# A change to a kernel

A Trainium2 kernel in raw Bass. Each change is traced through the code before it is run; then its result is given, and at the end why.

## The inputs

From the reference program:

~~~python
kernel_name = 'mk_perceiver_d1_seqx_r8_81eca4'
~~~

The reference program's inputs, by name, type and shape:

~~~text
x: float32 [1, 64, 128]
ctx_768: float32 [1, 6272, 96]
L0_xattn_Wq: float32 [128, 1024]
L0_xattn_Wk: float32 [96, 1024]
L0_xattn_Wv: float32 [96, 1024]
L0_xattn_Wout: float32 [1024, 128]
L0_xattn_bout: float32 [128]
L0_attn_Wq: float32 [128, 128]
L0_attn_Wk: float32 [128, 128]
L0_attn_Wv: float32 [128, 128]
L0_attn_Wo: float32 [128, 128]
L0_attn_qn_w: float32 [8]
L0_attn_kn_w: float32 [8]
L0_ffn_Wg: float32 [128, 8]
L0_ffn_W1: float32 [8, 128, 512]
L0_ffn_b1: float32 [8, 512]
L0_ffn_W2: float32 [8, 512, 128]
L0_ffn_b2: float32 [8, 128]
L0_ffn_Ws1: float32 [128, 512]
L0_ffn_bs1: float32 [512]
L0_ffn_Ws2: float32 [512, 128]
L0_ffn_bs2: float32 [128]
~~~

## The kernel

This version passes the check below. Parts that the changes do not touch are left out, as marked.

~~~python
from contextlib import ExitStack
import concourse.bass as bass
from concourse import mybir
F32 = mybir.dt.float32
F32R = mybir.dt.float32r
BF16 = mybir.dt.bfloat16
U32 = mybir.dt.uint32
ALU = mybir.AluOpType
ACT = mybir.ActivationFunctionType
AX = mybir.AxisListType
TOK, DM = 64, 128
KEYS, CD = 6272, 96
XH, XD = 8, 128
Q = XH * TOK
QB = Q // 128
TILE = 128
TPC = 7
CHUNK = TPC * TILE
NCH = KEYS // CHUNK
SPANS = [(0,)] + [(c, c + 1) for c in range(1, NCH, 2)]
NSP = len(SPANS)
R32, RHI, RLO = 3, 4, 3
HALF = CHUNK // 2
XSCALE = 1.5 * XD ** -0.5
SH, SD = 16, 8
NE, FF = 8, 512
FC = FF // 128
EPB = 2
# ... lines 29 to 39 stand in the diff
            return ctx.enter_context(nc.sbuf_tensor(name, shape, dt))
        def pb(name, shape, dt=F32):
            return ctx.enter_context(nc.psum_tensor(name, shape, dt))
        def sem(name):
            return ctx.enter_context(nc.semaphore(name))
        x_sb = sb("x_sb", [TOK, DM])
        xb = sb("xb", [2 * TOK, DM])
        warm = sb("warm", [128, 512], BF16)
        bout_b = sb("bout_b", [TOK, DM])
# ... lines 49 to 56 stand in the diff
        Bm = sb("Bm", [CD + 1, XH, DM + 1])
        ctx32 = [sb(f"ctx32_{p}", [CD, CHUNK]) for p in range(R32)]
        ctx_hi = [sb(f"ctx_hi_{p}", [CD + 1, CHUNK], F32R) for p in range(RHI)]
        ctx_lo = [sb(f"ctx_lo_{p}", [CD, CHUNK], F32R) for p in range(RLO)]
        val32 = [sb(f"val32_{p}", [128, TPC, CD + 1]) for p in range(2)]
        val_hi = [sb(f"val_hi_{p}", [128, TPC, CD + 1], F32R) for p in range(2)]
        val_lo = [sb(f"val_lo_{p}", [128, TPC, CD + 1], F32R) for p in range(2)]
        q_hi = [sb(f"q_hi_{p}", [CD + 1, Q], F32R) for p in range(2)]
        q_lo = sb("q_lo", [CD, Q], F32R)
        mx = [sb(f"mx_{p}", [128, QB]) for p in range(2)]
        m_run = [sb(f"m_run_{p}", [128, QB], F32R) for p in range(2)]
# ... lines 68 to 79 left out
        xnT = sb("xnT", [DM, 2 * TOK])
        xr = [sb(f"xr_{i}", [2 * TOK, DM]) for i in range(4)]
        x1 = sb("x1", [TOK, DM])
        rs_x = sb("rs_x", [2 * TOK, XH // 2])
# ... lines 84 to 93 left out
        qm = sb("qm", [128, 2, TOK])
        km = sb("km", [128, 8, TOK])
        vm = sb("vm", [128, 8, 17])
        smax = sb("smax", [128, 8])
        sd = sb("sd", [128, 8, TOK])
        pe_ = sb("pe_", [128, 8, TOK])
        pT = sb("pT", [128, 4, 128])
        rsum = sb("rsum", [128, 8])
        ao = sb("ao", [128, 8, 8])
# ... lines 103 to 109 stand in the diff
        sel_sb = sb("sel_sb", [8, 8 * TOK])
        halves = sb("halves", [TOK, 128])
        nlm = sb("nlm", [TOK, 1])
        le = sb("le", [TOK, NE])
        ls = sb("ls", [TOK, 1])
        lr = sb("lr", [TOK, 1])
        pr = sb("pr", [TOK, NE])
# ... lines 117 to 119 left out
        wsum = sb("wsum", [TOK, 1])
        wr = sb("wr", [TOK, 1])
        w2v = sb("w2v", [TOK, 2])
        c1 = sb("c1", [TOK, NE])
        c2 = sb("c2", [TOK, NE])
        cw = sb("cw", [TOK, NE + 1])
        cwd = sb("cwd", [TOK, NE, TOK])
# ... lines 127 to 135 stand in the diff
        PO = pb("PO", [128, 2, 512])
# ... lines 137 to 147 stand in the diff
        s_cv = [sem(f"val_{p}_loaded") for p in range(2)]
        s_ones = sem("constants_set")
        s_dz = sem("vector_constants_set")
        s_idr = sem("ident_rounded")
        s_ve = sem("variance_ready")
        s_pow = sem("inverse_root_ready")
        s_xn = sem("normed_ready")
        s_xnT_ps = sem("normed_transposed")
        s_xnT = sem("normed_T_ready")
# ... lines 157 to 175 left out
        s_ex = sem("probs_ready")
# ... lines 177 to 188 left out
        s_x1 = sem("x1_copied")
# ... lines 190 to 196 left out
        s_km = sem("k_masked")
        s_vm = sem("v_masked")
        s_ss = sem("self_scores_ready")
        s_sd = sem("self_scores_shifted")
        s_sp = sem("self_probs_ready")
        s_pt = sem("self_probs_transposed")
        s_ptc = sem("self_probs_T_ready")
# ... lines 204 to 219 left out
        s_th = sem("tanh_ready")
        s_hs = sem("silu_ready")
# ... lines 222 to 225 left out
        ident = cst[:, C_ID:C_ID + 128]
        block = ctx.enter_context(nc.Block())
        max_blocks, broadcast_after = {}, {}
        for s, span in enumerate(SPANS[:-1]):
            after = SPANS[s + 1]
            todo = [(c, b) for c in after for b in range(QB)]
            slots = [(span[0], t) for t in (0, 1, 2, 3, 3, 4, 5, 5)] if len(span) == 1 else \
                [(span[0], t) for t in (1, 2, 3, 4)] + [(span[1], t) for t in (0, 1, 2, 3)]
# ... lines 234 to 245 stand in the diff
            sp.dma_start(wo_x[:, :, :], wout).then_inc(s_wv, 16)
            sp.dma_start(val32[0][:, :, 0:CD], ctx_n[0]).then_inc(s_cv[0], 16)
            sp.dma_start(ctx32[1][:, :], ctx_t[:, 1, :]).then_inc(s_ct[1], 16)
            sp.dma_start(ctx32[2][:, :], ctx_t[:, 2, :]).then_inc(s_ct[2], 16)
            sp.dma_start(val32[1][:, :, 0:CD], ctx_n[1]).then_inc(s_cv[1], 16)
            sp.dma_start(wqkv_sb[:, :], wqkv).then_inc(s_aw, 16)
            sp.dma_start(woT_sb[:, :, :], wo_t).then_inc(s_aw, 16)
            sp.dma_start(nw[:, :], norm_w).then_inc(s_aw, 16)
            sp.dma_start(wg_sb[:, :], wg).then_inc(s_fb, 16)
            sp.dma_start(b1_sb[:, 0:NB, :], b1_rows).then_inc(s_fb, 16)
            sp.dma_start(b1_sb[0:FC, NB, :], bs1_rows).then_inc(s_fb, 16)
            sp.dma_start(b2_sb[:, :], b2_rows).then_inc(s_fb, 16)
            sp.dma_start(sel_sb[:, :], sel8).then_inc(s_fb, 16)
            sp.dma_start(w2_sb[:, NE, :, :], ws2).then_inc(s_fw2, 16)
            def load_ctx(c):
                sp.wait_ge(s_hi, c - R32 + 1)
                sp.wait_ge(s_lo, c - R32 + 1)
                sp.dma_start(ctx32[c % R32][:, :], ctx_t[:, c, :]).then_inc(s_ct[c % R32], 16)
            def load_val(c):
# ... lines 265 to 279 stand in the diff
        @block.gpsimd
        def _(pool):
            fills = [(expo[:, :], -0.5), (Bm[:, :, :], 0.0), (Bm[CD:CD + 1, :, DM:DM + 1], 1.0), (halves[:, :], 0.5),
# ... lines 283 to 294 stand in the diff
                    pool.wait_ge(s_sc, TPC * (c - RLO + 1))
                pool.tensor_tensor(ctx_lo[c % RLO][:, :], ctx32[c % R32][:, :],
                                   ctx_hi[c % RHI][0:CD, :].bitcast(F32), ALU.subtract).then_inc(s_lo, 1)
            def low_values(c):
                pool.wait_ge(s_vh, c + 1)
                if c >= 2:
                    pool.wait_ge(s_pv, TPC * (c - 1))
                pool.tensor_tensor(val_lo[c % 2][:, :, :], val32[c % 2][:, :, :],
                                   val_hi[c % 2][:, :, :].bitcast(F32), ALU.subtract).then_inc(s_vl, 1)
            def max_change(s):
                pool.wait_ge(s_mb, s + 1)
                if s == 0:
                    pool.wait_ge(s_dz, 3)
                if s >= 1:
# ... lines 309 to 333 stand in the diff
                    act.wait_ge(s_pv, TPC * (c - 1))
                act.activation(val_hi[c % 2][:, :, :], val32[c % 2][:, :, :], ACT.Copy).then_inc(s_vh, 1)
            for j in range(2):
                act.wait_ge(s_A_ps, j + 1)
                act.activation(A[:, 4 * j:4 * j + 4, :], PS[:, j, 0:4 * CD].rearrange("p (h c) -> p h c", h=4),
                               ACT.Copy, scale=XSCALE).then_inc(s_A, 1)
            act.wait_ge(s_q_ps, 1)
            act.activation(q_hi[0][0:CD, :], PO[0:CD, 0, :], ACT.Copy).then_inc(s_qh, 1)
            act.wait_ge(s_qh, 1)
            act.activation(q_hi[1][0:CD, :], q_hi[0][0:CD, :].bitcast(F32), ACT.Copy).then_inc(s_qh, 1)
            act.wait_ge(s_ones, 6 + RHI + 2)
            high_values(0)
            for j in range(2):
                act.wait_ge(s_B_ps, j + 1)
                act.activation(Bm[0:CD, 4 * j:4 * j + 4, 0:DM], PS[0:CD, j, :].rearrange("p (h c) -> p h c", h=4),
                               ACT.Copy).then_inc(s_B, 1)
            def max_rows(s):
                act.wait_ge(s_bc, s + 1)
                if s >= 2:
                    act.wait_ge(s_sc, tiles_before[s - 1])
# ... lines 354 to 359 stand in the diff
                for t in range(TPC):
                    n = TPC * c + t
                    act.wait_ge(s_sc, n + 1)
                    if n >= 3:
                        act.wait_ge(s_pv, n - 2)
                    act.activation(p_hi[n % 3][:, :], PS[:, n % 2, :], ACT.Exp).then_inc(s_eh, 1)
# ... lines 366 to 380 stand in the diff
            act.wait_ge(s_qkv, 1)
            act.activation(sq[:, :], PO[0:TOK, 0, 0:2 * DM], ACT.Square).then_inc(s_sq, 1)
# ... lines 383 to 390 stand in the diff
            for n, b in enumerate([NB] + list(range(NB))):
# ... lines 392 to 398 stand in the diff
            def link(ins):
                steps[0] += 1
                ins.then_inc(s_dve, 1)
                dve.wait_ge(s_dve, steps[0])
            def layer_norm(n, src, copies):
                link(dve.bn_stats(st[:, :], src))
                link(dve.bn_aggr(mv[:, :], st[:, :]))
                dve.tensor_scalar(ve[:, :], mv[:, 1:2], LN_EPS, None, ALU.add).then_inc(s_ve, 1)
                dve.wait_ge(s_pow, n)
                dve.tensor_scalar(xn[:, :], src, mv[:, 0:1], rstd[:, 0:1], ALU.subtract,
                                  ALU.mult).then_inc(s_xn, 1)
                dve.wait_ge(s_xnT_ps, n)
                if copies == 2:
                    dve.tensor_copy(xnT[:, :].rearrange("p (a t) -> p a t", a=2),
# ... lines 413 to 418 stand in the diff
            dve.memset(acc[:, :], 0.0).then_inc(s_dz, 1)
            dve.memset(xb[TOK:2 * TOK, :], 0.0).then_inc(s_dz, 1)
            dve.wait_ge(s_x, 16)
            layer_norm(1, x_sb[:, :], 1)
            def high_part(c):
                dve.wait_ge(s_ct[c % R32], 16 * (c // R32 + 1))
                if c >= RHI:
                    dve.wait_ge(s_sc, TPC * (c - RHI + 1))
                dve.tensor_copy(ctx_hi[c % RHI][0:CD, :], ctx32[c % R32][:, :]).then_inc(s_hi, 1)
            def reduce_block(c, b):
                dve.wait_ge(s_mm, QB * c + b + 1)
                if b == 0 and c >= 2:
                    dve.wait_ge(s_mc, c - 1)
                dve.tensor_reduce(mx[c % 2][:, b:b + 1], PM[:, b % 2, :, 0:HALF], AX.XY, ALU.max).then_inc(s_mr, 1)
            def running_max(c):
                dve.wait_ge(s_mr, QB * (c + 1))
                if c >= 1:
                    dve.wait_ge(s_mc, c)
                if c >= 2:
                    dve.wait_ge(s_bc, sum(span[-1] <= c - 2 for span in SPANS))
                dve.tensor_tensor(m_run[c % 2][:, :], mx[c % 2][:, :], m_run[1 - c % 2][:, :].bitcast(F32),
                                  ALU.max).then_inc(s_mc, 1)
            def low_probs(n):
                dve.wait_ge(s_ex, n + 1)
                if n >= 3:
# ... lines 444 to 449 stand in the diff
                    dve.wait_ge(s_cb, s)
                dve.tensor_tensor(acc[:, :], acc[:, :], alpha[:, :], ALU.mult).then_inc(s_am, 1)
            def add_sums(s):
                dve.wait_ge(s_am, s + 1)
                dve.wait_ge(s_pv, tiles_before[s + 1])
                dve.tensor_tensor(acc[:, :], acc[:, :], PO[0:CD + 1, s % 2, :], ALU.add).then_inc(s_cb, 1)
            dve.wait_ge(s_cst, 16)
# ... lines 457 to 469 stand in the diff
                for t in range(TPC):
                    low_probs(TPC * c + t)
                    if t == 0 and c + 3 < NCH:
                        high_part(c + 3)
                    if c == SPANS[s][0]:
                        if t == 2 and s >= 1:
                            add_sums(s - 1)
                        if t == 5:
                            scale_sums(s)
                    for item in max_blocks.get((c, t), []):
# ... lines 480 to 485 stand in the diff
                    dve.wait_ge(s_aw, 48)
                    link(dve.tensor_tensor(wn[:, :], nw[:, 0:1], nw[:, 1:2], ALU.mult))
                    link(dve.tensor_scalar(wmask[:, :], cst[:, C_ML:C_ML + 2], wn[:, 0:1], SD ** -0.5, ALU.mult,
                                           ALU.mult))
            add_sums(NSP - 1)
            dve.wait_ge(s_dz, 5)
            src = xb
            for g in range(XH // 2):
                Y = PM[:, g // 2, g % 2, 0:DM + 1]
                dve.wait_ge(s_y, g + 1)
                link(dve.reciprocal(rs_x[:, g:g + 1], Y[:, DM:DM + 1]))
                ins = dve.scalar_tensor_tensor(out=xr[g][:, :], in0=Y[:, 0:DM], scalar=rs_x[:, g:g + 1], in1=src[:, :],
                                               op0=ALU.mult, op1=ALU.add)
                if g == XH // 2 - 1:
                    ins.then_inc(s_fold, 1)
                else:
                    link(ins)
                src = xr[g]
            dve.wait_ge(s_x1p, 1)
            x1_ps = PS[0:TOK, 1, 0:DM]
            layer_norm(2, x1_ps, 2)
            dve.tensor_copy(x1[:, :], x1_ps).then_inc(s_x1, 1)
            dve.wait_ge(s_sq, 1)
            link(dve.tensor_reduce(ms[:, :], sq[:, :].rearrange("p (g d) -> p g d", d=SD), AX.X, ALU.add))
            dve.tensor_scalar(mse[:, :], ms[:, :], 1.0 / SD, RMS_EPS, ALU.mult, ALU.add).then_inc(s_mse, 1)
            dve.wait_ge(s_ones, 6 + RHI + 2)
            dve.tensor_tensor(vm[:, :, 0:16], PO[:, 0, 2 * DM:3 * DM].rearrange("p (g e) -> p g e", e=16),
                              cst[:, C_MV:C_MV + 8, None].to_broadcast([128, 8, 16]), ALU.mult).then_inc(s_vm, 1)
            dve.tensor_copy(vm[:, :, 16], cst[:, C_MV:C_MV + 8]).then_inc(s_vm, 1)
            dve.wait_ge(s_rt, 1)
            link(dve.reciprocal(rr[:, :], rroot[:, :]))
            dve.tensor_tensor(qkn[:, :].rearrange("p (g d) -> p g d", d=SD),
                              PO[0:TOK, 0, 0:2 * DM].rearrange("p (g d) -> p g d", d=SD),
                              rr[:, :, None].to_broadcast([TOK, 2 * SH, SD]), ALU.mult).then_inc(s_qkn, 1)
            dve.wait_ge(s_qkT, 1)
            dve.tensor_tensor(qm[:, :, :], PO[:, 1, None, 64:128].to_broadcast([128, 2, TOK]),
                              wmask[:, :, None].to_broadcast([128, 2, TOK]), ALU.mult).then_inc(s_qm, 1)
            for j in range(2):
                dve.tensor_tensor(km[:, 4 * j:4 * j + 4, :], PO[:, 1, None, 128:192].to_broadcast([128, 4, TOK]),
                                  cst[:, C_MR + 4 * j:C_MR + 4 * j + 4, None].to_broadcast([128, 4, TOK]),
# ... lines 526 to 535 stand in the diff
            for a in range(2):
                rows = slice(TOK * a, TOK * a + TOK)
                dve.tensor_tensor(ao[rows, :, :], O[rows, :, SD * a:SD * a + SD],
                                  rsum[rows, :, None].to_broadcast([TOK, 8, SD]), ALU.mult).then_inc(s_ao, 1)
            dve.wait_ge(s_aoT, 1)
            dve.tensor_copy(aoT[:, :, :], PO[0:DM // 2, 1, 192:320].rearrange("p (a t) -> p a t", a=2)).then_inc(s_aoTc, 1)
            dve.wait_ge(s_x1, 1)
            dve.wait_ge(s_pj, 1)
# ... lines 544 to 549 stand in the diff
            link(dve.reciprocal(lr[:, :], ls[:, :]))
            link(dve.tensor_scalar(pr[:, :], le[:, :], lr[:, 0:1], None, ALU.mult))
            link(dve.max(v8[:, :], pr[:, :]))
            dve.max_index(i8[:, :], v8[:, :], pr[:, :]).then_inc(s_dve, 1)
            steps[0] += 1
            link(dve.tensor_scalar(wsum[:, :], v8[:, 0:1], v8[:, 1:2], W_EPS, ALU.add, ALU.add))
            link(dve.reciprocal(wr[:, :], wsum[:, :]))
            dve.tensor_copy(if8[:, :], i8[:, 0:2]).then_inc(s_dve, 1)
            steps[0] += 1
            link(dve.tensor_scalar(w2v[:, :], v8[:, 0:2], wr[:, 0:1], None, ALU.mult))
            dve.tensor_scalar(c1[:, :], cst[0:TOK, C_IO:C_IO + NE], if8[:, 0:1], w2v[:, 0:1], ALU.is_equal,
                              ALU.mult).then_inc(s_dve, 1)
            steps[0] += 1
            link(dve.tensor_scalar(c2[:, :], cst[0:TOK, C_IO:C_IO + NE], if8[:, 1:2], w2v[:, 1:2], ALU.is_equal,
                                   ALU.mult))
            dve.tensor_tensor(cw[:, 0:NE], c1[:, :], c2[:, :], ALU.add).then_inc(s_cw, 1)
            dve.wait_ge(s_cw, 1)
            dve.tensor_tensor(cwd[:, :, :], cst[0:TOK, None, C_ID:C_ID + TOK].to_broadcast([TOK, NE, TOK]),
# ... lines 568 to 574 stand in the diff
            dve.tensor_copy(cwT[:, :], PO[0:NE + 1, 0, 0:TOK]).then_inc(s_cwTc, 1)
            for b in range(NB):
                silu(b + 1, b, 8 * TOK, PM[:, b // 2, b % 2, :])
# ... lines 578 to 584 stand in the diff
            dve.tensor_tensor(y[:, :], x2[:, :], PO[0:TOK, 1, 320:320 + DM], ALU.add).then_inc(s_fin, 1)
        @block.tensor
        def _(pe):
            def transpose_normed(n):
                pe.wait_ge(s_xn, n)
                pe.transpose(PO[:, 1, 0:TOK], xn[:, :], ident[0:TOK, 0:TOK]).then_inc(s_xnT_ps, 1)
# ... lines 591 to 611 stand in the diff
                    if c >= 1:
                        read = sum(span[-1] < c for span in SPANS)
                        pe.wait_ge(s_row, read)
                        pe.wait_ge(s_mb, read)
                if QB * c + b >= 2:
                    pe.wait_ge(s_mr, QB * c + b - 1)
                for j in range(2):
                    last = pe.matmul(PM[:, b % 2, j, 0:HALF], q_hi[0][0:CD, 128 * b:128 * b + 128],
                                     ctx_hi[c % RHI][0:CD, HALF * j:HALF * j + HALF], start=True, stop=True)
                last.then_inc(s_mm, 1)
            def max_broadcast(s):
                c = SPANS[s][-1]
                pe.wait_ge(s_mc, c + 1)
                for b in range(QB):
                    last = pe.matmul(PM[:, 0, 0, 128 * b:128 * b + 128],
                                     m_run[c % 2][:, b:b + 1].to_broadcast([128, 128]), ident_r[:, :],
                                     start=True, stop=True)
                last.then_inc(s_bc, 1)
            def score(n):
                c, t = n // TPC, n % TPC
# ... lines 632 to 635 left out
                if n >= 2:
                    pe.wait_ge(s_ex, n - 1)
                keys = slice(TILE * t, TILE * t + TILE)
                S = PS[:, n % 2, :]
                hi, lo, q = ctx_hi[c % RHI], ctx_lo[c % RLO], q_hi[span_of[c] % 2]
                pe.matmul(S, lo[:, keys], q[0:CD, :], start=True, stop=False)
                pe.matmul(S, hi[0:CD, keys], q_lo[:, :], start=False, stop=False)
                pe.matmul(S, hi[:, keys], q[:, :], start=False, stop=True).then_inc(s_sc, 1)
            def sum_values(n):
                c, t = n // TPC, n % TPC
                s = span_of[c]
                first, last = n == tiles_before[s], n == tiles_before[s + 1] - 1
# ... lines 648 to 653 left out
                O = PO[0:CD + 1, s % 2, :]
# ... lines 655 to 658 left out
                pe.matmul(O, hi, p_lo[n % 3][:, :], start=False, stop=last).then_inc(s_pv, 1)
            pe.wait_ge(s_ones, 6 + RHI + 2)
# ... lines 661 to 663 left out
            max_block(0, 1)
            pe.wait_ge(s_wv, 32)
            for j in range(2):
                for h in range(4 * j, 4 * j + 4):
                    last = pe.matmul(PS[0:CD, j, DM * (h % 4):DM * (h % 4) + DM], wvT[:, h, :], wo_x[:, h, :],
                                     start=True, stop=True)
# ... lines 670 to 676 stand in the diff
            for c in range(NCH):
                for t in range(TPC):
                    n = TPC * c + t
                    score(n)
                    if n >= 2:
                        sum_values(n - 2)
                    for item in max_blocks.get((c, t), []):
                        max_block(*item)
                    if (c, t) in broadcast_after:
# ... lines 686 to 691 stand in the diff
                    h = g + a * XH // 2
# ... lines 693 to 698 stand in the diff
            def biases(b):
                pe.matmul(PM[:, b // 2, b % 2, :], b1_sb[:, b, :], sel_sb[:, :], start=True, stop=False,
                          skip_group_check=True)
            pe.wait_ge(s_fb, 80)
            biases(0)
            biases(1)
            transpose_normed(2)
            pe.wait_ge(s_xnT, 2)
            pe.wait_ge(s_aw, 48)
# ... lines 708 to 729 stand in the diff
            last.then_inc(s_so, 1)
            pe.wait_ge(s_ao, 2)
            pe.transpose(PO[0:DM // 2, 1, 192:320], ao[:, :, :].rearrange("p g e -> p (g e)"), ident).then_inc(s_aoT, 1)
            pe.wait_ge(s_aoTc, 1)
# ... lines 734 to 750 stand in the diff
            pe.wait_ge(s_cwd, 1)
            pe.matmul(PS[:, 1, :], halves[:, :], cwd[:, :, :].rearrange("p e t -> p (e t)"),
                      start=True, stop=True).then_inc(s_cwb, 1)
            acc_y = PO[0:TOK, 1, 320:320 + DM]
            pe.wait_ge(s_cwTc, 1)
            pe.matmul(acc_y, cwT[:, :], b2_sb[:, :], start=True, stop=False)
            pe.wait_ge(s_fw2, 32)
            pe.wait_ge(s_ws2, 1)
            pe.wait_ge(s_hs, 1)
            for f in range(FC):
                pe.matmul(acc_y, hs[NB][:, TOK * f:TOK * f + TOK], w2_sb[:, NE, f, :], start=False, stop=False)
# ... lines 762 to 768 stand in the diff
    import numpy as np
    c = np.zeros((128, C_W), np.float32)
    c[:, C_ID:C_ID + 128] = np.eye(128)
    r = np.arange(128)
    h = r // SD
    for g in range(8):
# ... lines 775 to 778 left out
    c[:, C_IO:C_IO + NE] = np.arange(NE)
    c[:, C_FO:C_FO + TOK] = r[:, None] % TOK == np.arange(TOK)
    sel = np.repeat(np.eye(8, dtype=np.float32), TOK, axis=1)
    return c, sel
def kernel(**inputs):
    import numpy as np
    import concourse.bacc as bacc
    from concourse.bass_utils import run_bass_kernel_spmd
    g = {n.removeprefix("L0_"): np.asarray(a) for n, a in inputs.items()}
    ctx = g["ctx_768"][0].reshape(NCH, TILE, TPC, CD)
    v_cols = np.arange(DM).reshape(2, 8, SD).transpose(1, 0, 2).reshape(-1)
    consts, sel = _constants()
    arrays = {
# ... lines 792 to 799 stand in the diff
        "wqkv": np.concatenate([g["attn_Wq"].T, g["attn_Wk"].T, g["attn_Wv"].T[:, v_cols]], axis=1),
        "wo_t": g["attn_Wo"].T.reshape(2, DM // 2, DM).transpose(1, 0, 2),
        "norm_w": np.stack([np.tile(g["attn_qn_w"], SH), np.tile(g["attn_kn_w"], SH)], axis=1),
        "wg": g["ffn_Wg"],
        "w1": g["ffn_W1"].transpose(1, 0, 2),
        "w2": g["ffn_W2"].reshape(NE, FC, 128, DM).transpose(2, 0, 1, 3),
        "ws1": g["ffn_Ws1"],
        "ws2": g["ffn_Ws2"].reshape(FC, 128, DM).transpose(1, 0, 2),
        "b1_rows": g["ffn_b1"].reshape(NB, 8, 128).transpose(1, 0, 2),
        "bs1_rows": g["ffn_bs1"].reshape(FC, 128),
        "b2_rows": np.concatenate([g["ffn_b2"], g["ffn_bs2"][None]], axis=0),
        "consts": consts,
# ... lines 812 to 815 left out
    for name, a in arrays.items():
        a = np.ascontiguousarray(a)
        sent[f"in_{name}"] = a
        aps.append(nc.dram_tensor(f"in_{name}", a.shape, mybir.dt.from_np(a.dtype), kind="ExternalInput").ap())
    out = nc.dram_tensor("out", (TOK, DM), F32, kind="ExternalOutput").ap()
    build(nc, *aps, out)
    result = run_bass_kernel_spmd(nc, [sent], core_ids=[0])
    return result.results[0]["out"].reshape(1, TOK, DM)
~~~

## The check

Each version is built for the chip and then run in the instruction-level simulator with its race detector on. The run must end, and the outputs must be finite and agree with the reference within bounds. A version can fail by a data race, a semaphore race, a deadlock, NaN or inf, wrong values, a read of memory that it has not written, or a refusal by the build. The simulator fills memory that was never written with NaN and refuses most reads of bytes that still belong to an earlier tile.

## Change 1, to the kernel above

~~~diff
--- before.py
+++ after.py
@@ -29,11 +29,13 @@
 NB = NE // EPB
 LN_EPS, RMS_EPS, W_EPS, SHARED = 1e-5, 1.1920928955078125e-07, 1e-9, 0.1
 LOWEST = -3.0e38
+RW1 = 3
+SPLIT_SLOTS = [(2, 5), (3, 1), (3, 5), (4, 1), (4, 5), (5, 1), (5, 5), (6, 1), (6, 4)]
 WARM = 11
 C_ID, C_MR, C_ML, C_MV, C_IO = 0, 128, 136, 138, 146
 C_FO = 154
 C_W = 218
-def build(nc, x, ctx_n, ctx_t, wq_t, wk_t, wv_t, wout, bout, wqkv, wo_t, norm_w, wg, w1, w2, ws1, ws2,
+def build(nc, x, ctx_n, ctx_t, wqk_t, wv_t, wout, bout, wqkv, wo_t, norm_w, wg, w1, w2, ws1, ws2,
           b1_rows, bs1_rows, b2_rows, consts, sel8, out):
     with ExitStack() as ctx:
         def sb(name, shape, dt=F32):
@@ -49,8 +51,7 @@
         cst = sb("cst", [128, C_W])
         ident_r = sb("ident_r", [128, 128], F32R)
         expo = sb("expo", [TOK, 1])
-        wqT = sb("wqT", [128, XH, DM])
-        wkT = sb("wkT", [128, XH, CD])
+        wqk = sb("wqk", [128, XH, DM + CD])
         wvT = sb("wvT", [128, XH, CD])
         wo_x = sb("wo_x", [128, XH, DM])
         A = sb("A", [128, XH, CD])
@@ -103,7 +104,11 @@
         aoT = sb("aoT", [DM // 2, 2, TOK])
         x2 = sb("x2", [TOK, DM])
         wg_sb = sb("wg_sb", [DM, NE])
-        w1_sb = sb("w1_sb", [DM, NE + 1, FF])
+        w1_in = sb("w1_in", [DM, RW1, FF])
+        w1_rest = [sb(f"w1_rest_{i}", [DM, FF]) for i in range(2)]
+        w1_part = [sb(f"w1_part_{i}", [DM, NE + 1, FF], BF16) for i in range(3)]
+        x_part = [sb(f"x_part_{i}", [DM, TOK], BF16) for i in range(3)]
+        x_rest = sb("x_rest", [DM, TOK])
         w2_sb = sb("w2_sb", [128, NE + 1, FC, DM])
         b1_sb = sb("b1_sb", [8, NB + 1, 128])
         b2_sb = sb("b2_sb", [NE + 1, DM])
@@ -127,9 +132,8 @@
         dummy = sb("table_dummy", [1, 2])
         rroot = sb("rroot", [TOK, 2 * SH])
         cwT = sb("cwT", [NE + 1, TOK])
-        th = [sb(f"th_{b}", [128, 8 * TOK]) for b in range(NB + 1)]
+        th = [sb(f"th_{b}", [128, 8 * TOK]) for b in range(2)]
         hs = [sb(f"hs_{b}", [128, 8 * TOK]) for b in range(NB + 1)]
-        hw = [sb(f"hw_{b}", [128, 8 * TOK]) for b in range(NB)]
         y = sb("y", [TOK, DM])
         PM = pb("PM", [128, 2, 2, 512])
         PS = pb("PS", [128, 2, 512])
@@ -137,11 +141,14 @@
         s_x = sem("x_loaded")
         s_cst = sem("consts_loaded")
         s_bout = sem("bout_loaded")
-        s_wq = sem("wq_loaded")
-        s_wk = sem("wk_loaded")
+        s_wqk = [sem(f"wqk_{j}_loaded") for j in range(2)]
         s_wv = sem("wv_wout_loaded")
         s_aw = sem("attn_weights_loaded")
-        s_fw1 = sem("w1_loaded")
+        s_w1 = [sem(f"w1_{i}_loaded") for i in range(RW1)]
+        s_wh = sem("w1_high_ready")
+        s_wm = sem("w1_middle_ready")
+        s_wr = [sem("w1_rest_ready"), sem("w1_low_ready")]
+        s_xp = sem("x_part_ready")
         s_fw2 = sem("w2_loaded")
         s_fb = sem("ffn_small_loaded")
         s_ct = [sem(f"ctx32_{p}_loaded") for p in range(R32)]
@@ -234,12 +241,16 @@
             for slot, item in zip(slots, todo):
                 max_blocks.setdefault(slot, []).append(item)
             broadcast_after[(span[-1], TPC - 1 if len(span) == 1 else TPC - 2)] = s + 1
+        split_at = {}
+        for e in range(NE + 1):
+            split_at.setdefault(SPLIT_SLOTS[e], []).append(e)
         span_of = {c: s for s, span in enumerate(SPANS) for c in span}
         tiles_before = [TPC * span[0] for span in SPANS] + [TPC * NCH]
         @block.sync
         def _(sp):
             sp.dma_start(x_sb[:, :], x).then_inc(s_x, 16)
-            sp.dma_start(wkT[:, :, :], wk_t).then_inc(s_wk, 16)
+            sp.dma_start(cst[:, :], consts).then_inc(s_cst, 16)
+            sp.dma_start(wqk[:, 4:8, :], wqk_t[:, 4:8, :]).then_inc(s_wqk[1], 16)
             sp.dma_start(ctx32[0][:, :], ctx_t[:, 0, :]).then_inc(s_ct[0], 16)
             sp.dma_start(bout_b[:, :], bout.rearrange("(a n) -> a n", a=1).to_broadcast([TOK, DM])).then_inc(s_bout, 16)
             sp.dma_start(wvT[:, :, :], wv_t).then_inc(s_wv, 16)
@@ -265,15 +276,25 @@
                 sp.wait_ge(s_vh, c - 1)
                 sp.wait_ge(s_vl, c - 1)
                 sp.dma_start(val32[c % 2][:, :, 0:CD], ctx_n[c]).then_inc(s_cv[c % 2], 16)
+            def load_w1(e):
+                if e >= RW1:
+                    sp.wait_ge(s_wr[0], e - RW1 + 1)
+                sp.dma_start(w1_in[:, e % RW1, :], ws1 if e == NE else w1[:, e, :]).then_inc(s_w1[e % RW1], 16)
             load_ctx(3)
             load_val(2)
-            sp.dma_start(w1_sb[:, 0:NE, :], w1).then_inc(s_fw1, 16)
-            sp.dma_start(w1_sb[:, NE, :], ws1).then_inc(s_fw1, 16)
+            for e in range(RW1):
+                load_w1(e)
             sp.dma_start(w2_sb[:, 0:NE, :, :], w2).then_inc(s_fw2, 16)
             for c in range(3, NCH):
                 if c + 1 < NCH:
                     load_ctx(c + 1)
                 load_val(c)
+                for e in range(RW1, NE + 1):
+                    if SPLIT_SLOTS[e - RW1][0] == c - 2:
+                        load_w1(e)
+            for e in range(RW1, NE + 1):
+                if SPLIT_SLOTS[e - RW1][0] >= NCH - 2:
+                    load_w1(e)
             sp.wait_ge(s_fin, 1)
             sp.dma_start(out, y[:, :]).then_inc(s_out, 16)
             sp.wait_ge(s_out, 16)
@@ -283,12 +304,14 @@
                      (cw[:, NE:NE + 1], SHARED), (vm[:, :, 16:17], 0.0)]
             fills += [(ctx_hi[p][CD:CD + 1, :].bitcast(F32), 1.0) for p in range(RHI)]
             fills += [(val32[p][:, :, CD:CD + 1], 1.0) for p in range(2)]
-            for n, (place, value) in enumerate(fills):
-                pool.memset(place, value).then_inc(s_ones, 1)
-                pool.wait_ge(s_ones, n + 1)
             def inverse_root(n):
                 pool.wait_ge(s_ve, n)
                 pool.tensor_tensor(rstd[:, :], ve[:, :], expo[:, :], ALU.pow).then_inc(s_pow, 1)
+            for n, (place, value) in enumerate(fills):
+                if n == 2:
+                    inverse_root(1)
+                pool.memset(place, value).then_inc(s_ones, 1)
+                pool.wait_ge(s_ones, n + 1)
             def low_part(c):
                 pool.wait_ge(s_hi, c + 1)
                 if c >= RLO:
@@ -309,25 +332,35 @@
                     pool.wait_ge(s_al, s)
                 pool.tensor_tensor(m_diff[:, :], m_row[1 - s % 2][:, :], m_row[s % 2][:, :],
                                    ALU.subtract).then_inc(s_df, 1)
-            inverse_root(1)
             low_part(0)
             low_values(0)
             low_part(1)
             max_change(0)
             low_part(2)
+            def rests_of_w1(e):
+                pool.wait_ge(s_wh, e + 1)
+                if e >= 2:
+                    pool.wait_ge(s_wr[1], e - 1)
+                pool.tensor_tensor(w1_rest[e % 2][:, :], w1_in[:, e % RW1, :], w1_part[0][:, e, :],
+                                   ALU.subtract).then_inc(s_wr[0], 1)
+                pool.wait_ge(s_wm, e + 1)
+                pool.tensor_tensor(w1_part[2][:, e, :], w1_rest[e % 2][:, :], w1_part[1][:, e, :],
+                                   ALU.subtract).then_inc(s_wr[1], 1)
             for c in range(NCH):
                 if c + 1 < NCH:
                     low_values(c + 1)
-                if c + 3 < NCH:
-                    low_part(c + 3)
+                if c >= 1 and c + 2 < NCH:
+                    low_part(c + 2)
+                for t in range(TPC):
+                    for e in split_at.get((c, t), []):
+                        rests_of_w1(e)
                 if c == SPANS[span_of[c]][-1] and span_of[c] + 1 < NSP:
                     max_change(span_of[c] + 1)
             inverse_root(2)
             inverse_root(3)
         @block.scalar
         def _(act):
-            act.dma_start(wqT[:, :, :], wq_t).then_inc(s_wq, 16)
-            act.dma_start(cst[:, :], consts).then_inc(s_cst, 16)
+            act.dma_start(wqk[:, 0:4, :], wqk_t[:, 0:4, :]).then_inc(s_wqk[0], 16)
             def high_values(c):
                 act.wait_ge(s_cv[c % 2], 16 * (c // 2 + 1))
                 if c >= 2:
@@ -354,6 +387,9 @@
                     act.wait_ge(s_df, s)
                 act.activation(q_hi[s % 2][CD:CD + 1, :], PM[CD:CD + 1, 0, 0, :], ACT.Copy, scale=-1.0).then_inc(s_row, 1)
                 act.activation(m_row[s % 2][:, :], PM[0:CD + 1, 0, 0, :], ACT.Copy).then_inc(s_mb, 1)
+            def high_w1(e):
+                act.wait_ge(s_w1[e % RW1], 16 * (e // RW1 + 1))
+                act.activation(w1_part[0][:, e, :], w1_in[:, e % RW1, :], ACT.Copy).then_inc(s_wh, 1)
             max_rows(0)
             for c in range(NCH):
                 s = span_of[c]
@@ -366,15 +402,17 @@
                     if n >= 2:
                         act.wait_ge(s_pl, n - 1)
                     act.activation(p32[n % 2][:, :], PS[:, n % 2, :], ACT.Exp).then_inc(s_ex, 1)
+                    if (c, t) in broadcast_after:
+                        max_rows(broadcast_after[(c, t)])
                     if t == 2 and c + 1 < NCH:
                         high_values(c + 1)
+                    for e in split_at.get((c, t), []):
+                        high_w1(e)
                     if t == 3 and c == SPANS[s][0]:
                         act.wait_ge(s_df, s + 1)
                         if s >= 1:
                             act.wait_ge(s_am, s)
                         act.activation(alpha[:, :], m_diff[:, :], ACT.Exp).then_inc(s_al, 1)
-                if c == SPANS[s][-1] and s + 1 < NSP:
-                    max_rows(s + 1)
             act.wait_ge(s_fw2, 32)
             act.activation(w2_sb[:, NE, :, :], w2_sb[:, NE, :, :], ACT.Copy, scale=0.5 * SHARED).then_inc(s_ws2, 1)
             act.activation(dummy[:, 0:1], cst[0:1, 0:1], ACT.Sqrt).then_inc(s_dm, 1)
@@ -383,8 +421,9 @@
             act.wait_ge(s_mse, 1)
             act.activation(rroot[:, :], mse[:, :], ACT.Sqrt).then_inc(s_rt, 1)
             act.activation(dummy[:, 1:2], cst[0:1, 0:1], ACT.Exp).then_inc(s_dm, 1)
-            act.wait_ge(s_sd, 1)
-            act.activation(pe_[:, :, :], sd[:, :, :], ACT.Exp).then_inc(s_sp, 1)
+            for j in range(2):
+                act.wait_ge(s_sd, j + 1)
+                act.activation(pe_[:, 4 * j:4 * j + 4, :], sd[:, 4 * j:4 * j + 4, :], ACT.Exp).then_inc(s_sp, 1)
             act.wait_ge(s_nl, 1)
             act.activation(le[:, :], PO[0:TOK, 0, 384:384 + NE], ACT.Exp, bias=nlm[:, 0:1],
                            accum_out=ls[:, :]).then_inc(s_le, 1)
@@ -392,7 +431,9 @@
                 w = FC * TOK if b == NB else 8 * TOK
                 src = PS[:, 0, 0:w] if b == NB else PM[:, b // 2, b % 2, :]
                 act.wait_ge(s_hid, n + 1)
-                act.activation(th[b][:, 0:w], src, ACT.Tanh, scale=0.5).then_inc(s_th, 1)
+                if n >= 2:
+                    act.wait_ge(s_hs, n - 1)
+                act.activation(th[n % 2][:, 0:w], src, ACT.Tanh, scale=0.5).then_inc(s_th, 1)
         @block.vector
         def _(dve):
             steps = [0]
@@ -413,6 +454,7 @@
                                     PO[:, 1, None, 0:TOK].to_broadcast([128, 2, TOK])).then_inc(s_xnT, 1)
                 else:
                     dve.tensor_copy(xnT[:, 0:TOK], PO[:, 1, 0:TOK]).then_inc(s_xnT, 1)
+                    dve.wait_ge(s_xnT, n)
             dve.memset(warm[:, :], 0.0).then_inc(s_wz, 1)
             dve.memset(m_run[1][:, :].bitcast(F32), LOWEST).then_inc(s_dz, 1)
             dve.memset(m_row[1][:, :], LOWEST).then_inc(s_dz, 1)
@@ -444,6 +486,9 @@
                     dve.wait_ge(s_pv, n - 2)
                 dve.tensor_tensor(p_lo[n % 3][:, :], p32[n % 2][:, :], p_hi[n % 3][:, :].bitcast(F32),
                                   ALU.subtract).then_inc(s_pl, 1)
+            def middle_w1(e):
+                dve.wait_ge(s_wr[0], e + 1)
+                dve.tensor_copy(w1_part[1][:, e, :], w1_rest[e % 2][:, :]).then_inc(s_wm, 1)
             def scale_sums(s):
                 dve.wait_ge(s_al, s + 1)
                 if s >= 1:
@@ -457,13 +502,12 @@
             dve.tensor_copy(ident_r[:, :], ident).then_inc(s_idr, 1)
             high_part(0)
             dve.wait_ge(s_dz, 4)
+            for b in range(QB):
+                reduce_block(0, b)
+            running_max(0)
             dve.wait_ge(s_qh, 1)
             dve.tensor_tensor(q_lo[:, :], PO[0:CD, 0, :], q_hi[0][0:CD, :].bitcast(F32), ALU.subtract).then_inc(s_ql, 1)
-            for b in range(QB):
-                reduce_block(0, b)
-                if b == 1:
-                    high_part(1)
-            running_max(0)
+            high_part(1)
             high_part(2)
             for c in range(NCH):
                 s = span_of[c]
@@ -480,6 +524,8 @@
                         reduce_block(*item)
                         if item[1] == QB - 1:
                             running_max(item[0])
+                    for e in split_at.get((c, t), []):
+                        middle_w1(e)
                 if c == 1:
                     dve.wait_ge(s_bout, 16)
                     dve.tensor_tensor(xb[0:TOK, :], x_sb[:, :], bout_b[:, :], ALU.add).then_inc(s_dz, 1)
@@ -526,10 +572,15 @@
                                   ALU.mult).then_inc(s_km, 1)
             dve.wait_ge(s_ss, 1)
             S = PS[:, 0, :].rearrange("p (g m) -> p g m", g=8)
-            link(dve.tensor_reduce(smax[:, :], S, AX.X, ALU.max))
-            dve.tensor_tensor(sd[:, :, :], S, smax[:, :, None].to_broadcast([128, 8, TOK]), ALU.subtract).then_inc(s_sd, 1)
-            dve.wait_ge(s_pt, 1)
-            dve.tensor_copy(pT[:, :, :], PS[:, 1, :].rearrange("p (g m) -> p g m", g=4)).then_inc(s_ptc, 1)
+            for j in range(2):
+                g = slice(4 * j, 4 * j + 4)
+                link(dve.tensor_reduce(smax[:, g], S[:, g, :], AX.X, ALU.max))
+                dve.tensor_tensor(sd[:, g, :], S[:, g, :], smax[:, g, None].to_broadcast([128, 4, TOK]),
+                                  ALU.subtract).then_inc(s_sd, 1)
+            for j in range(2):
+                dve.wait_ge(s_pt, j + 1)
+                src = PS[:, 1, 0:256] if j == 0 else PO[:, 1, 0:256]
+                dve.tensor_copy(pT[:, 2 * j:2 * j + 2, :], src.rearrange("p (g m) -> p g m", g=2)).then_inc(s_ptc, 1)
             dve.wait_ge(s_so, 1)
             O = PO[:, 0, 0:8 * 17].rearrange("p (g e) -> p g e", e=17)
             link(dve.reciprocal(rsum[:, :], O[:, :, 16]))
@@ -544,6 +595,12 @@
             dve.tensor_tensor(x2[:, :], x1[:, :], PO[0:TOK, 0, 256:384], ALU.add).then_inc(s_x2, 1)
             dve.wait_ge(s_x2, 1)
             layer_norm(3, x2[:, :], 1)
+            dve.tensor_copy(x_part[0][:, :], xnT[:, 0:TOK]).then_inc(s_xp, 1)
+            dve.wait_ge(s_xp, 1)
+            link(dve.tensor_tensor(x_rest[:, :], xnT[:, 0:TOK], x_part[0][:, :], ALU.subtract))
+            dve.tensor_copy(x_part[1][:, :], x_rest[:, :]).then_inc(s_xp, 1)
+            dve.wait_ge(s_xp, 2)
+            dve.tensor_tensor(x_part[2][:, :], x_rest[:, :], x_part[1][:, :], ALU.subtract).then_inc(s_xp, 1)
             dve.wait_ge(s_lg, 1)
             dve.tensor_reduce(nlm[:, :], PO[0:TOK, 0, 384:384 + NE], AX.X, ALU.max, negate=True).then_inc(s_nl, 1)
             dve.wait_ge(s_le, 1)
@@ -568,7 +625,7 @@
                               cw[:, 0:NE, None].to_broadcast([TOK, NE, TOK]), ALU.mult).then_inc(s_cwd, 1)
             def silu(n, b, w, src):
                 dve.wait_ge(s_th, n + 1)
-                dve.scalar_tensor_tensor(out=hs[b][:, 0:w], in0=th[b][:, 0:w], scalar=1.0, in1=src,
+                dve.scalar_tensor_tensor(out=hs[b][:, 0:w], in0=th[n % 2][:, 0:w], scalar=1.0, in1=src,
                                          op0=ALU.add, op1=ALU.mult).then_inc(s_hs, 1)
             silu(0, NB, FC * TOK, PS[:, 0, 0:FC * TOK])
             dve.wait_ge(s_cwT, 1)
@@ -578,7 +635,7 @@
                 dve.wait_ge(s_hs, b + 2)
                 dve.wait_ge(s_cwb, 1)
                 cwb = PS[:, 1, :].rearrange("p (e t) -> p e t", e=NE)[:, EPB * b:EPB * b + EPB, None, :]
-                dve.tensor_tensor(hw[b][:, :].rearrange("p (e f t) -> p e f t", e=EPB, f=FC),
+                dve.tensor_tensor(hs[b][:, :].rearrange("p (e f t) -> p e f t", e=EPB, f=FC),
                                   hs[b][:, :].rearrange("p (e f t) -> p e f t", e=EPB, f=FC),
                                   cwb.to_broadcast([128, EPB, FC, TOK]), ALU.mult).then_inc(s_hw, 1)
             dve.wait_ge(s_yn, 1)
@@ -591,21 +648,23 @@
             pe.wait_ge(s_wz, 1)
             for _ in range(WARM):
                 pe.matmul(PM[:, 0, 0, :], warm[:, 0:128], warm[:, :], start=True, stop=True)
-            pe.wait_ge(s_wq, 16)
-            pe.wait_ge(s_wk, 16)
+            pe.wait_ge(s_cst, 16)
+            transpose_normed(1)
             for j in range(2):
+                pe.wait_ge(s_wqk[j], 16)
                 for h in range(4 * j, 4 * j + 4):
-                    last = pe.matmul(PS[:, j, CD * (h % 4):CD * (h % 4) + CD], wqT[:, h, :], wkT[:, h, :],
+                    last = pe.matmul(PS[:, j, CD * (h % 4):CD * (h % 4) + CD], wqk[:, h, 0:DM], wqk[:, h, DM:DM + CD],
                                      start=True, stop=True)
                 last.then_inc(s_A_ps, 1)
-            pe.wait_ge(s_cst, 16)
-            transpose_normed(1)
             pe.wait_ge(s_xnT, 1)
             for h in range(XH):
                 if h % 4 == 0:
                     pe.wait_ge(s_A, h // 4 + 1)
                 last = pe.matmul(PO[0:CD, 0, TOK * h:TOK * h + TOK], A[:, h, :], xnT[:, 0:TOK], start=True, stop=True)
             last.then_inc(s_q_ps, 1)
+            def keep_warm(n, bank):
+                for _ in range(n):
+                    pe.matmul(bank, warm[:, 0:128], warm[:, :], start=True, stop=True)
             def max_block(c, b):
                 if b == 0:
                     pe.wait_ge(s_hi, c + 1)
@@ -670,7 +729,9 @@
                 last.then_inc(s_B_ps, 1)
             max_block(0, 2)
             max_block(0, 3)
+            keep_warm(8, PO[:, 1, :])
             max_broadcast(0)
+            keep_warm(3, PO[:, 1, :])
             pe.wait_ge(s_ql, 1)
             pe.wait_ge(s_qh, 2)
             pe.wait_ge(s_B, 2)
@@ -686,6 +747,8 @@
                         max_broadcast(broadcast_after[(c, t)])
             for n in range(TPC * NCH - 2, TPC * NCH):
                 sum_values(n)
+            pe.wait_ge(s_ex, TPC * NCH)
+            keep_warm(4, PS[:, 1, :])
             pe.wait_ge(s_cb, NSP)
             for g in range(XH // 2):
                 for a in range(2):
@@ -693,6 +756,7 @@
                     last = pe.matmul(PM[TOK * a:TOK * a + TOK, g // 2, g % 2, 0:DM + 1],
                                      acc[:, TOK * h:TOK * h + TOK], Bm[:, h, :], start=True, stop=True)
                 last.then_inc(s_y, 1)
+            keep_warm(7, PS[:, 0, :])
             pe.wait_ge(s_fold, 1)
             pe.matmul(PS[0:TOK, 1, 0:DM], cst[:, C_FO:C_FO + TOK], xr[XH // 2 - 1][:, :], start=True,
                       stop=True).then_inc(s_x1p, 1)
@@ -708,22 +772,30 @@
             pe.matmul(PO[:, 0, 0:3 * DM], xnT[:, :], wqkv_sb[:, :], start=True, stop=True).then_inc(s_qkv, 1)
             biases(2)
             biases(3)
+            keep_warm(4, PS[:, 0, :])
             pe.wait_ge(s_qkn, 1)
             pe.transpose(PO[:, 1, 64:128], qkn[:, 0:DM], ident[0:TOK, 0:TOK])
             pe.transpose(PO[:, 1, 128:192], qkn[:, DM:2 * DM], ident[0:TOK, 0:TOK]).then_inc(s_qkT, 1)
+            keep_warm(3, PS[:, 0, :])
             pe.wait_ge(s_qm, 1)
-            pe.wait_ge(s_km, 2)
-            pe.matmul(PS[:, 0, :], qm[:, :, :].rearrange("p a t -> p (a t)"),
-                      km[:, :, :].rearrange("p g m -> p (g m)"), start=True, stop=True).then_inc(s_ss, 1)
-            pe.wait_ge(s_sp, 1)
-            for g in range(4):
-                last = pe.transpose(PS[:, 1, 128 * g:128 * g + 128],
-                                    pe_[:, 2 * g:2 * g + 2, :].rearrange("p g m -> p (g m)"), ident)
-            last.then_inc(s_pt, 1)
+            for j in range(2):
+                pe.wait_ge(s_km, j + 1)
+                last = pe.matmul(PS[:, 0, 256 * j:256 * j + 256], qm[:, :, :].rearrange("p a t -> p (a t)"),
+                                 km[:, 4 * j:4 * j + 4, :].rearrange("p g m -> p (g m)"), start=True, stop=True)
+            last.then_inc(s_ss, 1)
+            pe.wait_ge(s_x1, 1)
+            keep_warm(6, PS[:, 1, :])
+            for j in range(2):
+                pe.wait_ge(s_sp, j + 1)
+                for g in range(2 * j, 2 * j + 2):
+                    bank = PS[:, 1, :] if j == 0 else PO[:, 1, :]
+                    last = pe.transpose(bank[:, 128 * (g % 2):128 * (g % 2) + 128],
+                                        pe_[:, 2 * g:2 * g + 2, :].rearrange("p g m -> p (g m)"), ident)
+                last.then_inc(s_pt, 1)
             pe.matmul(PS[:, 0, 0:FC * TOK], b1_sb[0:FC, NB, :], sel_sb[0:FC, 0:FC * TOK], start=True, stop=False,
                       skip_group_check=True)
             pe.wait_ge(s_vm, 2)
-            pe.wait_ge(s_ptc, 1)
+            pe.wait_ge(s_ptc, 2)
             for g in range(4):
                 last = pe.matmul(PO[:, 0, 34 * g:34 * g + 34], pT[:, g, :],
                                  vm[:, 2 * g:2 * g + 2, :].rearrange("p g e -> p (g e)"), start=True, stop=True)
@@ -734,17 +806,24 @@
             for a in range(2):
                 last = pe.matmul(PO[0:TOK, 0, 256:384], aoT[:, a, :], woT_sb[:, a, :], start=(a == 0), stop=(a == 1))
             last.then_inc(s_pj, 1)
+            keep_warm(7, PS[:, 1, :])
             transpose_normed(3)
             pe.wait_ge(s_xnT, 3)
             pe.matmul(PO[0:TOK, 0, 384:384 + NE], xnT[:, 0:TOK], wg_sb[:, :], start=True, stop=True).then_inc(s_lg, 1)
-            pe.wait_ge(s_fw1, 32)
+            pe.wait_ge(s_wh, NE + 1)
+            pe.wait_ge(s_wr[1], NE + 1)
             for b in [NB] + list(range(NB)):
-                blocks = FC if b == NB else 8
+                count = FC if b == NB else 8
                 bank = PS[:, 0, :] if b == NB else PM[:, b // 2, b % 2, :]
-                for j in range(blocks):
-                    e = NE if b == NB else EPB * b + j // FC
-                    last = pe.matmul(bank[:, TOK * j:TOK * j + TOK], w1_sb[:, e, 128 * (j % FC):128 * (j % FC) + 128],
-                                     xnT[:, 0:TOK], start=False, stop=(j == blocks - 1), skip_group_check=True)
+                for xp in range(3):
+                    pe.wait_ge(s_xp, xp + 1)
+                    for j in range(count):
+                        e = NE if b == NB else EPB * b + j // FC
+                        for wp in range(3 - xp):
+                            last = pe.matmul(bank[:, TOK * j:TOK * j + TOK],
+                                             w1_part[wp][:, e, 128 * (j % FC):128 * (j % FC) + 128],
+                                             x_part[xp][:, :], start=False, stop=(j == count - 1 and xp == 2),
+                                             skip_group_check=True)
                 last.then_inc(s_hid, 1)
             pe.wait_ge(s_cw, 1)
             pe.transpose(PO[0:NE + 1, 0, 0:TOK], cw[:, :], ident[0:TOK, 0:TOK]).then_inc(s_cwT, 1)
@@ -762,7 +841,7 @@
             for b in range(NB):
                 pe.wait_ge(s_hw, b + 1)
                 for j in range(8):
-                    last = pe.matmul(acc_y, hw[b][:, TOK * j:TOK * j + TOK], w2_sb[:, EPB * b + j // FC, j % FC, :],
+                    last = pe.matmul(acc_y, hs[b][:, TOK * j:TOK * j + TOK], w2_sb[:, EPB * b + j // FC, j % FC, :],
                                      start=False, stop=(b == NB - 1 and j == 7))
             last.then_inc(s_yn, 1)
 def _constants():
@@ -792,8 +871,8 @@
         "x": g["x"][0],
         "ctx_n": ctx,
         "ctx_t": ctx.transpose(3, 0, 2, 1).reshape(CD, NCH, CHUNK),
-        "wq_t": g["xattn_Wq"].reshape(DM, XH, XD).transpose(2, 1, 0),
-        "wk_t": g["xattn_Wk"].reshape(CD, XH, XD).transpose(2, 1, 0),
+        "wqk_t": np.concatenate([g["xattn_Wq"].reshape(DM, XH, XD), g["xattn_Wk"].reshape(CD, XH, XD)],
+                                axis=0).transpose(2, 1, 0),
         "wv_t": g["xattn_Wv"].reshape(CD, XH, XD).transpose(2, 1, 0),
         "wout": g["xattn_Wout"].reshape(XH, XD, DM).transpose(1, 0, 2),
         "bout": g["xattn_bout"],
~~~

### Trace

1. Hunks in diff order.
- Constants: `RW1`, `SPLIT_SLOTS`; `wq_t`, `wk_t` become `wqk_t`.
- SBUF: `wqk` replaces `wqT`/`wkT`; `w1_in`, `w1_rest`, `w1_part`, `x_part`, `x_rest` replace `w1_sb`; `th` drops to two, `hw` goes.
- Semaphores: `s_wqk`, `s_w1`, `s_wh`, `s_wm`, `s_wr`, `s_xp`.
- Sync: `cst` and half of `wqk` load here; `load_w1` streams w1.
- Pool: `inverse_root(1)` moves into the fills; `low_part(c + 2)`; `rests_of_w1`.
- Scalar: `high_w1`, earlier `max_rows`, Exp in halves, `th[n % 2]`.
- Vector: extra `s_xnT` wait, `middle_w1`, prologue order, halves of `sd` and `pT`, `x_part`, in-place `hs`.
- PE: transpose first, `keep_warm` into PO/PS banks, split transposes, six bf16 products, `hs` as final operand.
- Host: concatenated `wqk_t`.

2. Space. New: 6144 (`w1_in`) + 4096 (`w1_rest`) + 27648 (`w1_part`) + 384 + 256 = 38528. Gone: 18432 + 6144 (`th`) + 8192 (`hw`) = 32768. `wqk` is 8·224·4 = 7168, as both old tensors were. Net +5760 bytes. Running sum: through `m_run` 83828; lines 68 to 79, judged from uses (`p_hi`, `p_lo`, `p32` 16384, `m_row` 4096, `m_diff`, `alpha`, `acc` 6144, small ones), about 111000; through `ao` about 128700; with `wg_sb` and the w1 group about 168300; `w2_sb`, `b1_sb`, `b2_sb`, `sel_sb` about 191800; the rest about 209900. The Trainium skill on SBUF gives about 208 KiB usable, 212992. It seems to fit by some 3 KB, but some declarations are left out, so a residual doubt stays. PSUM keeps its eight banks.

3. Weights. Concatenating (128,8,128) with (96,8,128) on axis 0 and transposing gives (128,8,224); `wqk[:, h, 0:DM]` and `wqk[:, h, DM:DM + CD]` match it. Dict and signature both place it after `ctx_t`. Each half has its own semaphore, awaited before that j. `cst` is still awaited by PE before the transpose.

4. Does the early `inverse_root(1)` read `expo` unwritten? It runs at n == 2, after `pool.wait_ge(s_ones, n + 1)` for fills 0 and 1, and fill 0 is `expo`. The Vector engine reaches `s_ve` with no Pool dependency. No cycle.

5. Prologue. Vector now does the four reductions and `running_max(0)` before `q_lo`. PE issues `max_block(0, 2)`, `(0, 3)`, `max_broadcast(0)` and only then `pe.wait_ge(s_ql, 1)`, so nothing waits backwards. `m_run[1]` is covered by `s_dz` 4. `high_part(1)` follows, and Pool's `low_part(1)` simply waits for it.

6. Ring `w1_in`. Slot e % 3: `load_w1(3)` waits `s_wr[0]` 1, the subtract of e = 0, which itself waited for `s_wh` 1, so both readers of slot 0 are done. `high_w1(3)` waits `s_w1[0]` 32; e = 8 waits `s_w1[2]` 48 after `s_wr[0]` 6. One semaphore per slot keeps a wait from being met by another DMA. `w1_rest[e % 2]`: the e = 2 write follows `s_wr[1]` 1, which follows `s_wm` 1. Both readers closed.

7. Deadlock: NCH = 7, spans (0), (1,2), (3,4), (5,6). The tight place is (3,1). Vector stops in `middle_w1(1)` for `s_wr[0]` 2. Pool at c = 3 first does `low_values(4)`, needing `s_vh` 5, which the Scalar engine gives only at (3,2). Can it get there? Exp 23 needs `s_sc` 24, `s_pl` 22 (`low_probs(21)`, done at (3,0)) and `s_pv` 21. PE's score 23 needs `s_ex` 22, and its `sum_values(21)` comes after score 23. So exp 23 finishes, `high_values(4)` needs `s_pv` 21 (sum 20, issued at (3,1), whose `p_lo` exists), and val 4 has been requested after `s_vl` 3. Pool then passes `low_part(5)` (`s_sc` 21) and `s_wh` 2. Progress holds.

8. The same at (4,1): `low_values(5)` wants `s_vh` 6 at (4,2). `load_val(5)` sits behind `load_w1(3)`, which needs only `s_wr[0]` 1 from (2,5). `s_pv` 28 needs sum 27, issued at (4,1) with `low_probs(27)` from (3,6). At (5,1), `load_val(6)` sits behind `load_w1(5)`, needing `s_wr[0]` 3 from (3,5). The last, e = 8 at (6,4), needs `s_wr[0]` 6 from (5,1). `low_part(c + 2)` for c = 1..4 yields chunks 3..6, each one chunk before its scores. No cycle found.

9. `max_rows(2)` now runs at (2,5), after exp 19. It awaits `s_bc` 3; PE broadcasts at (2,5) after `running_max(4)` at Vector (2,3), before `middle_w1(0)`. `q_hi[0]`'s last row was used by span 0, closed by `s_sc` 7; span 1 reads `q_hi[1]`. At (4,5), `s_sc` 21 closes `q_hi[1]`. `max_change(2)` follows in Pool, and alpha at (3,3) awaits `s_df` 3.

10. `keep_warm` banks. PO bank 1 in the prologue: its only reader, the `xnT` copy, is closed by `s_xnT` 1; `q_hi`/`q_lo` read bank 0. PS 1 after the scores: `s_ex` 49 covers both Exp reads, since the PSUM page says ScalarE is strict FIFO. PS 0 before `s_fold` has the same cover. PS 0 during qkv has no reader, while `x1_ps` lives in PS 1. PS 1 before the probs: `pe.wait_ge(s_x1, 1)` closes the `x1` read, Vector reads only PS 0 meanwhile. After `s_pj`: PS 1 was released by `s_ptc` 2, and the shared bias in PS 0 is untouched.

11. Self attention halves. Two `start=True` products in PS 0 cover disjoint columns and never accumulate. Second-half transposes go to PO bank 1, whose qk readers are closed by `s_qm` and `s_km` 2, while Vector copies PS 1. The bias into PS 0 follows `s_sp` 2, hence `s_sd` 2, so S is read. `aoT` at columns 192:320 follows `s_ptc` 2.

12. FFN values. Parts: hi, then middle of the rest, then low of the rest; products x0·(w0,w1,w2), x1·(w0,w1), x2·w0 leave an error near fp32 size. They accumulate on biases that set the bits over every used column. `x_part` reads `xnT` after `s_xnT` 3, which the new wait supplies. All nine experts are gated by `s_wh` 9 and `s_wr[1]` 9; `s_wm` is implied. bf16 pairs are legal on PE, and every narrow write goes to SBUF.

13. `th[n % 2]`: trip n = 2 waits `s_hs` 1, n = 4 waits 3, and Vector indexes the same n. Could that wait cycle? Silu(0) precedes Vector's `s_cwT` wait, and PE issues all hidden blocks first. In-place `hs[b]` uses identical patterns after `s_hs` b + 2, with PE awaiting `s_hw`.

14. Forecast: pass. The riskiest access is the cross-engine w1 split, closed by `pool.wait_ge(s_wh, e + 1)` and `sp.wait_ge(s_wr[0], e - RW1 + 1)`. The remaining doubt is the SBUF total of step 2, which cannot be formed exactly.

Verdict before the run: it passes the check (chance of passing: 83 in 100).

### Result

The version passed the check.

## Why change 1 passed

A near version deadlocked:

~~~text
DeadlockException: Deadlock detected!
simulate(): machine quiescent with 40 timeline(s) still parked — deadlock:
  core 0 I-103: parked on SemWait { wait: SyncWait { sync_type: semaphore, id: 112, ant_name: Some("w1_rest_ready"), wait_mode: sem_ge_imm, wait_value: Some(2), wait_reg: None }, receive_overhead_ns: 0 }
  core 0 I-1445: parked on SemWait { wait: SyncWait { sync_type: semaphore, id: 150, ant_name: Some("probs_lo_ready"), wait_mode: sem_ge_imm, wait_value: Some(24), wait_reg: None }, receive_overhead_ns: 29 }
~~~

From that version to this one:

~~~diff
--- before.py
+++ after.py
@@ -350,6 +350,6 @@
                 if c + 1 < NCH:
                     low_values(c + 1)
-                if c + 3 < NCH:
-                    low_part(c + 3)
+                if c >= 1 and c + 2 < NCH:
+                    low_part(c + 2)
                 for t in range(TPC):
                     for e in split_at.get((c, t), []):
~~~

The place most open to breaking is Pool's trip c = 3, where `rests_of_w1(1)` follows the trip's `low_part` in program order. Vector stops at slot (3,1) in `middle_w1(1)` until `s_wr[0]` reaches 2. At that point it has run `low_probs(22)`, so `s_pl` stands at 23.

In the near version Pool first ran `low_part(6)`, which waits for `s_sc` 7·(6−3+1) = 28. Score 27 needs `s_ex` 26, which is the Exp of n = 25. That Exp waits for `s_pl` 24, which is `low_probs(23)`, and `low_probs(23)` stands behind `middle_w1(1)` on Vector. The ring closes. I-1445, parked on `probs_lo_ready` at 24, fits that Exp; PE's `sum_values(23)`, which reads `p_lo` and whose waits are left out, would likely stop at the same count. I-103, parked on `w1_rest_ready` at 2, is likely `middle_w1(1)` or Sync's `load_w1(4)`; both wait for the same increment. Pool's own wait is not among the printed lines.

With `low_part(c + 2)`, trip 3 runs `low_part(5)` and asks only for `s_sc` 21, which the scores of chunks 0 to 2 supply. Pool then reaches `rests_of_w1(1)` and Vector goes on. Chunk 6 moves to trip 4, by which time slot (3,1) is past. The rule comes from the code: a wait placed before an increment in one queue must not depend on work behind that increment's waiter.

On a chip. No chip run of this version is shown, and a pass in the simulator leaves that open.

The trace in hindsight. The forecast was right. Step 7 decided it: it names (3,1) as the tight place, stops Vector in `middle_w1(1)` at `s_wr[0]` 2, and lets Pool pass `low_part(5)` on `s_sc` 21. Recounted: `s_pl` 22, `s_pv` 21 and `s_vh` 5 all hold, as do step 8's `s_pv` 28 and `s_wr[0]` 6. One remark in step 8 is false: `low_part(c + 2)` in trip c stands two chunks before its scores, not one, as chunk 3 in trip 1 shows; the finding of no cycle does not rest on it. Step 2's running sums rest on left-out declarations and guesses at their sizes; the pass settles that the build found space. Step 14 ranks the `w1` split itself as riskiest rather than the `low_part` distance, though step 7 had closed the latter.

To carry over. When new cross-engine work is inserted into software-pipelined loops, check each wait that precedes it on its queue: here, whether the prefetch distance of `low_part` demands scores that lie behind the engine waiting for the new work.
